# Softplus in the mixer phase rewritten around a log1p correction term, with its scratch slots, semaphores and engine split reworked; dtx moved to GpSimd

A Trainium2 kernel in raw Bass, reviewed for correctness before it was run.

## The reference

~~~python
import numpy as np
import jax
import jax.numpy as jnp
def _softmax(x, axis=-1):
    return jax.nn.softmax(x, axis=axis)
def _gelu(x):
    return jax.nn.gelu(x, approximate=True)
def _silu(x):
    return jax.nn.silu(x)
def _sigmoid(x):
    return jax.nn.sigmoid(x)
def _layernorm(x, axis=-1, eps=1e-05):
    m = jnp.mean(x, axis=axis, keepdims=True)
    v = jnp.var(x, axis=axis, keepdims=True)
    return (x - m) / jnp.sqrt(v + eps)
def _scatter_add(tgt, idx, src, axis=0):
    return tgt.at[idx].add(src)
def _segment_sum(src, seg, n):
    return jax.ops.segment_sum(src, seg, n)
kernel_name = 'mk_seq_postln_d1_jaxref_r2_6e38d6'
def setup_inputs(seed: int=0):
    np.random.seed(seed)
    _w = jnp.asarray
    def _L0_attn_setup():
        import jax, jax.numpy as jnp
        import numpy as np
        def silu(x):
            return x * jax.nn.sigmoid(x)
        key = jax.random.key(seed)
        ks = jax.random.split(key, 9)
        d_model, d_inner, d_state, d_conv, dt_rank = (512, 1024, 16, 4, 64)
        B, L = (2, 512)
        s = 0.02
        return {'hidden_states': jax.random.normal(ks[0], (B, L, d_model), jnp.float32), 'in_proj_w': jax.random.normal(ks[1], (2 * d_inner, d_model), jnp.float32) * s, 'conv_w': jax.random.normal(ks[2], (d_inner, 1, d_conv), jnp.float32) * 0.2, 'conv_b': jax.random.normal(ks[3], (d_inner,), jnp.float32) * 0.1, 'x_proj_w': jax.random.normal(ks[4], (dt_rank + 2 * d_state, d_inner), jnp.float32) * s, 'dt_proj_w': jax.random.normal(ks[5], (d_inner, dt_rank), jnp.float32) * dt_rank ** (-0.5), 'dt_proj_b': jax.random.normal(ks[6], (d_inner,), jnp.float32) - 4.0, 'A_log': jnp.log(jnp.tile(jnp.arange(1.0, d_state + 1.0, dtype=jnp.float32)[None, :], (d_inner, 1))), 'D': jnp.ones((d_inner,), jnp.float32), 'out_proj_w': jax.random.normal(ks[7], (d_model, d_inner), jnp.float32) * s}
    _L0_attn_in = _L0_attn_setup()
    def _L0_ffn_setup():
        import jax, jax.numpy as jnp
        import numpy as np
        EPS = 1e-05
        def _quantize(W):
            gamma = jnp.mean(jnp.abs(W))
            return jnp.clip(jnp.round(W / (gamma + EPS)), -1.0, 1.0)
        key = jax.random.key(seed)
        k_x, k_w1, k_b1, k_w2, k_b2 = jax.random.split(key, 5)
        n_embd = 512
        d_ff = 4 * n_embd
        B, S = (4, 2048)
        bound1 = 1.0 / np.sqrt(n_embd)
        bound2 = 1.0 / np.sqrt(d_ff)
        x = jax.random.normal(k_x, (B, S, n_embd), dtype=jnp.float32)
        W1 = jax.random.uniform(k_w1, (d_ff, n_embd), jnp.float32, -bound1, bound1)
        b1 = jax.random.uniform(k_b1, (d_ff,), jnp.float32, -bound1, bound1)
        W2 = jax.random.uniform(k_w2, (n_embd, d_ff), jnp.float32, -bound2, bound2)
        b2 = jax.random.uniform(k_b2, (n_embd,), jnp.float32, -bound2, bound2)
        return {'x': x, 'W1': W1, 'b1': b1, 'W2': W2, 'b2': b2}
    _L0_ffn_in = _L0_ffn_setup()
    _d = {'L0_attn_hidden_states': _L0_attn_in['hidden_states'], 'L0_attn_in_proj_w': _L0_attn_in['in_proj_w'], 'L0_attn_conv_w': _L0_attn_in['conv_w'], 'L0_attn_conv_b': _L0_attn_in['conv_b'], 'L0_attn_x_proj_w': _L0_attn_in['x_proj_w'], 'L0_attn_dt_proj_w': _L0_attn_in['dt_proj_w'], 'L0_attn_dt_proj_b': _L0_attn_in['dt_proj_b'], 'L0_attn_A_log': _L0_attn_in['A_log'], 'L0_attn_D': _L0_attn_in['D'], 'L0_attn_out_proj_w': _L0_attn_in['out_proj_w'], 'L0_ffn_W1': _L0_ffn_in['W1'], 'L0_ffn_b1': _L0_ffn_in['b1'], 'L0_ffn_W2': _L0_ffn_in['W2'], 'L0_ffn_b2': _L0_ffn_in['b2']}
    _x0 = _d['L0_attn_hidden_states']
    _d['L0_attn_hidden_states'] = jax.random.normal(jax.random.fold_in(jax.random.key(seed), 1), (2, 4096, 512), dtype=_x0.dtype)
    del _x0
    return _d
def reference(L0_attn_hidden_states, L0_attn_in_proj_w, L0_attn_conv_w, L0_attn_conv_b, L0_attn_x_proj_w, L0_attn_dt_proj_w, L0_attn_dt_proj_b, L0_attn_A_log, L0_attn_D, L0_attn_out_proj_w, L0_ffn_W1, L0_ffn_b1, L0_ffn_W2, L0_ffn_b2):
    def _L0_attn_ref(hidden_states, in_proj_w, conv_w, conv_b, x_proj_w, dt_proj_w, dt_proj_b, A_log, D, out_proj_w):
        import jax, jax.numpy as jnp
        import numpy as np
        def silu(x):
            return x * jax.nn.sigmoid(x)
        Bsz, L, _ = hidden_states.shape
        d_inner, d_state = A_log.shape
        dt_rank = dt_proj_w.shape[1]
        K = conv_w.shape[-1]
        xz = jnp.einsum('bld,ed->ble', hidden_states, in_proj_w)
        x, z = (xz[..., :d_inner], xz[..., d_inner:])
        xp = jnp.pad(x, ((0, 0), (K - 1, 0), (0, 0)))
        w = conv_w[:, 0, :]
        x = sum((xp[:, k:k + L, :] * w[:, k] for k in range(K))) + conv_b
        x = silu(x)
        x_dbl = jnp.einsum('bld,ed->ble', x, x_proj_w)
        dt = x_dbl[..., :dt_rank]
        Bm = x_dbl[..., dt_rank:dt_rank + d_state]
        Cm = x_dbl[..., dt_rank + d_state:]
        dt = jax.nn.softplus(jnp.einsum('blr,dr->bld', dt, dt_proj_w) + dt_proj_b)
        A = -jnp.exp(A_log)
        deltaA = jnp.exp(jnp.einsum('bld,dn->bldn', dt, A))
        deltaB_u = jnp.einsum('bld,bln,bld->bldn', dt, Bm, x)
        def step(h, inp):
            dA_t, dBu_t, c_t = inp
            h = dA_t * h + dBu_t
            y_t = jnp.einsum('bdn,bn->bd', h, c_t)
            return (h, y_t)
        h0 = jnp.zeros((Bsz, d_inner, d_state), deltaA.dtype)
        _, ys = jax.lax.scan(step, h0, (deltaA.transpose(1, 0, 2, 3), deltaB_u.transpose(1, 0, 2, 3), Cm.transpose(1, 0, 2)))
        y = ys.transpose(1, 0, 2) + x * D
        y = y * silu(z)
        return jnp.einsum('bld,ed->ble', y, out_proj_w)
    def _L0_ffn_ref(x, W1, b1, W2, b2):
        import jax, jax.numpy as jnp
        import numpy as np
        EPS = 1e-05
        def _quantize(W):
            gamma = jnp.mean(jnp.abs(W))
            return jnp.clip(jnp.round(W / (gamma + EPS)), -1.0, 1.0)
        Wq1 = _quantize(W1)
        Wq2 = _quantize(W2)
        h = jax.nn.relu(jnp.einsum('bsd,fd->bsf', x, Wq1) + b1)
        out = jnp.einsum('bsf,df->bsd', h, Wq2) + b2
        return out
    x = L0_attn_hidden_states
    x = _layernorm(x + _L0_attn_ref(x, L0_attn_in_proj_w, L0_attn_conv_w, L0_attn_conv_b, L0_attn_x_proj_w, L0_attn_dt_proj_w, L0_attn_dt_proj_b, L0_attn_A_log, L0_attn_D, L0_attn_out_proj_w), axis=-1)
    x = _layernorm(x + _L0_ffn_ref(x, L0_ffn_W1, L0_ffn_b1, L0_ffn_W2, L0_ffn_b2), axis=-1)
    return x
_drawn_inputs = setup_inputs
def setup_inputs(seed=0):
    import zlib
    import numpy as np
    out = dict(_drawn_inputs(seed))
    spreads = {'L0_attn_D': (1.0, 0.6)}
    factors = {'L0_attn_in_proj_w': 3.363,
     'L0_attn_conv_w': 3.618,
     'L0_attn_conv_b': 7.094,
     'L0_attn_x_proj_w': 8.0,
     'L0_attn_dt_proj_w': 8.0,
     'L0_attn_dt_proj_b': 8.0,
     'L0_attn_A_log': 8.0,
     'L0_attn_out_proj_w': 3.197,
     'L0_ffn_b1': 41.943,
     'L0_ffn_b2': 64.0}
    for name, (base, spread) in spreads.items():
        noise = np.random.default_rng([zlib.crc32(name.encode()), seed]).standard_normal(out[name].shape)
        drawn = base * np.exp(spread * noise) if base else spread * noise
        out[name] = jnp.asarray(drawn.astype(out[name].dtype))
    for name, factor in factors.items():
        out[name] = (out[name] * factor).astype(out[name].dtype)
    return out
~~~

## The kernel before

This version passed the check below.

Parts that the change does not touch are left out, as marked.

~~~python
from contextlib import ExitStack
import concourse.bass as bass
from concourse import mybir
F32 = mybir.dt.float32
F32R = mybir.dt.float32r
ALU = mybir.AluOpType
ACT = mybir.ActivationFunctionType
AX = mybir.AxisListType
P = 128
BATCH, SEQ, DM = 2, 4096, 512
DI, NS, KC, DTR = 1024, 16, 4, 64
DFF = 2048
TC = 512
CHUNKS = BATCH * SEQ // TC
CPB = SEQ // TC
NB = DI // P
KM = DM // P
TB = TC // P
HB = NB // 2
XD = DTR + 2 * NS
NJ = DFF // P
EPS_LN = 1e-5
EPS_Q = 1e-5
ONE_UP = 1.0 + 2.0 ** -23
STEPS = 2 * NS
class Chunk:
    def __init__(self, i, j, bases=None):
        self.i, self.j, self.par, self.bases = i, j, j % 2, bases
    def count(self, per_chunk, count):
        base = self.bases[per_chunk] if self.bases else self.i * (2 * per_chunk)
        return base + (self.j * per_chunk + count)
    def token(self):
        return self.i * TC + (self.par * SEQ + self.j // 2 * TC)
    def near(self, d):
        return Chunk(self.i, self.j + d, self.bases)
def wait(eng, sem, chunk, per_chunk, count):
    value = chunk.count(per_chunk, count)
    if not isinstance(value, int) or value > 0:
        eng.wait_ge(sem, value)
def walk(eng, body):
# ... lines 41 to 46 left out
KINDS = {"x": NB, "z": NB, "xd": 1, "ct": 1, "dt": NB, "y": NB, "o": TB}
CONV_STEP = 16
SLOTS = {}
# ... lines 50 to 56 left out
DT_AT = {17: (0,), 18: (1, 2), 19: (3, 4), 20: (5, 6), 21: (7,)}
for _s, _tiles in DT_AT.items():
    for _n, _i in enumerate(_tiles):
        SLOTS.setdefault((_s, _n), []).append(("dt", _i, ()))
Z_AT = {22: 2, 23: 3, 24: 4, 25: 5, 26: 6, 28: 7}
for _s, _i in Z_AT.items():
    for _tb in range(TB):
        SLOTS[_s, _tb] = [("z", _i, (_tb,))]
LN_STEP = 23
Z_SILU_STEP = STEPS - 1
SP_STEP = {19 + 2 * q: q for q in range(4)}
CONV_DONE = [(i // 2) * 2 * KC + 2 * (KC - 1) + i % 2 + 1 for i in range(NB)]
RESIDUAL_STEP = {10 + 2 * tb: tb for tb in range(TB)}
def banks():
    order = [("y", i) for i in range(NB)]
    for s in range(STEPS):
        for tb in range(TB):
            for kind, i, _ in SLOTS.get((s, tb), []):
                if (kind, i) not in order:
                    order.append((kind, i))
    return {name: n % 2 for n, name in enumerate(order)}
BANK = banks()
def mixer_phase(nc, x_tm, x_cm, w_in, conv_w, conv_b, w_xp, w_dt, b_dt, a_log, d_skip, w_out, b_rows, x1):
    ctx = ExitStack()
    with ctx:
        def sb(name, shape, dt=F32):
            return ctx.enter_context(nc.sbuf_tensor(name, shape, dt))
        def sem(name):
            return ctx.enter_context(nc.semaphore(name))
# ... lines 86 to 89 left out
        ident = sb("ident", [P, P])
        cw = sb("cw", [P, NB, KC])
        cb = sb("cb", [P, NB])
        bdt = sb("bdt", [P, NB])
        dsk = sb("dsk", [P, NB])
        aneg = sb("aneg", [P, NB, NS])
        minus1 = sb("minus1", [P, 1])
        ones = sb("ones_hb", [P, HB])
        epsln = sb("epsln", [P, 1])
        xt = sb("xt", [P, KM, TC])
        xres = sb("xres", [P, TB, DM])
        xpad = sb("xpad", [P, NB, KC - 1 + TC])
        hist = sb("hist", [P, 2, NB, KC - 1])
        x = sb("x", [P, 2, NB, TC])
        z = sb("z", [P, NB, TC])
        dt = sb("dt", [P, 2, NB, TC])
        dtx = sb("dtx", [P, NB, TC])
        yt = sb("yt", [P, TB, DI])
        bb = sb("bb", [P, 2, TC])
        dbu = sb("dbu", [P, 2, 2, TC])
        h = sb("h", [P, 2, HB, TC])
        carry = sb("carry", [P, 2, NS, NB])
        xdbl = sb("xdbl", [XD, TC])
        ct = sb("ct", [P, 2, TB, XD])
        stats = sb("stats", [P, TB, 6])
        mv = sb("mv", [P, TB, 2])
        lnv = sb("lnv", [P, TB])
        rstd = sb("rstd", [P, TB])
        def quarter(q):
            return slice(2 * q, 2 * q + 2)
        def t2(q):
            return xpad[:, 2 * (q % 2):2 * (q % 2) + 2, KC - 1:]
        def t3(q):
            return xpad[:, HB + 2 * (q % 2):HB + 2 * (q % 2) + 2, KC - 1:]
        G = [ctx.enter_context(nc.psum_tensor(f"gemm{i}", [P, 512], F32)) for i in range(2)]
        DA = [ctx.enter_context(nc.psum_tensor(f"decay{i}", [P, TC], F32)) for i in range(4)]
        HT = [ctx.enter_context(nc.psum_tensor(f"ht{i}", [P, 512], F32)) for i in range(2)]
        weights_in = sem("weights_in")
        alog_in = sem("alog_in")
        win_in = {kind: [sem(f"win_{kind}{i}") for i in range(2)] for kind in "xz"}
# ... lines 130 to 133 left out
        x1_out = sem("x1_out")
        consts_set = sem("consts_set")
        ident_zero = sem("ident_zero")
        ident_set = sem("ident_set")
# ... lines 138 to 143 left out
        hist_saved = sem("hist_saved")
        conv_step = sem("conv_step")
        x_ready = sem("x_ready")
        z_ready = sem("z_ready")
        abs_ready = sem("abs_ready")
        e_ready = sem("e_ready")
        u_ready = sem("u_ready")
        l1_ready = sem("l1_ready")
        l23_ready = sem("l23_ready")
        s1_ready = sem("s1_ready")
        abs2_ready = sem("abs2_ready")
        s_ready = sem("s_ready")
        log1p_ready = sem("log1p_ready")
        dt_ready = sem("dt_ready")
        dtx_ready = sem("dtx_ready")
        decay_ready = sem("decay_ready")
        dbu_ready = sem("dbu_ready")
        scanned = sem("scanned")
        carried = sem("carried")
# ... lines 163 to 171 left out
        N_WEIGHTS = 7
        SCANS = NS * NB
        DBUS = NS * HB
        ADDS = STEPS * TB
# ... lines 176 to 181 left out
        def _(sp):
# ... lines 183 to 185 left out
            def load_win(kind, i):
                block_of = i + (NB if kind == "z" else 0)
                sp.dma_start(win[:, i % 2, :, :], w_in[block_of]).then_inc(win_in[kind][i % 2], 16)
            def load_bb(c, n):
                wait(sp, dbu_ready, c, DBUS, (n - 1) * HB)
                sp.dma_start(bb[:, n % 2, :], b_rows[c.par, n:n + 1, :].to_broadcast([P, TC])).then_inc(bb_in[n % 2], 16)
            def store_b(f):
                wait_read(sp, "xd", f, 0)
                sp.dma_start(b_rows[f.par, :, :], xdbl[DTR:DTR + NS, :]).then_inc(b_out, 16)
            def store_x1(p, token):
                wait(sp, x1_ready, p, 1, 1)
                sp.dma_start(x1[bass.ds(token, TC), :].rearrange("(a p) e -> p a e", p=P), xres[:, :, :])\
                    .then_inc(x1_out, 16)
            def load_x(p, token):
                wait(sp, x1_out, p, 16, 0)
                sp.dma_start(xres[:, :, :], x_tm[bass.ds(token, TC), :].rearrange("(a p) e -> p a e", p=P))\
                    .then_inc(x_in, 16)
            first = Chunk(0, 0)
            load_xt(0, "x")
            load_win("x", 0)
# ... lines 206 to 213 left out
            for i in range(2, NB):
                wait_full(sp, "x", first, i - 2)
                load_win("x", i)
            store_b(first)
            def chunk(c, is_first, is_last):
                p, f = c.near(-1), c.near(1)
                fixed = isinstance(c.i, int)
                tok_c, tok_f, tok_p = (t if fixed else sp.snap(t) for t in (c.token(), f.token(), p.token()))
                if not is_last:
                    if is_first:
                        wait_full(sp, "x", c, NB - 1)
                    else:
                        wait_full(sp, "z", p, NB - 1)
                    load_xt(tok_f, "x")
# ... lines 228 to 231 left out
                load_bb(c, 1)
                if not is_first:
                    load_x(p, tok_p)
                if not is_last:
                    for i in range(2, NB):
                        wait_full(sp, "x", f, i - 2)
# ... lines 238 to 240 left out
                    wait_full(sp, "x", f, NB - 1)
                else:
                    for n in range(2, 5):
                        load_bb(c, n)
# ... lines 245 to 250 left out
                for i in (2, 3):
                    wait_full(sp, "z", c, i - 2)
                    load_win("z", i)
                if not is_last:
                    store_b(f)
                load_bb(c, 10)
# ... lines 257 to 260 left out
                load_bb(c, 15)
                if not is_first:
                    store_x1(p, tok_p)
            walk(sp, chunk)
            last = Chunk(CHUNKS // 2 - 1, 1)
            load_x(last, last.token())
            store_x1(last, last.token())
            wait(sp, x1_out, last, 16, 16)
        @block.gpsimd
        def _(pool):
            nc.gpsimd.memset(ones[:, :], 1.0).then_inc(consts_set, 1)
            nc.gpsimd.memset(minus1[:, :], -1.0).then_inc(consts_set, 1)
            nc.gpsimd.memset(epsln[:, :], EPS_LN).then_inc(consts_set, 1)
            nc.gpsimd.memset(ident[:, :], 0.0).then_inc(ident_zero, 1)
            pool.wait_ge(consts_set, 3)
            pool.wait_ge(ident_zero, 1)
            nc.gpsimd.affine_select(out=ident[:, :], in_=ident[:, :], compare_op=ALU.not_equal, fill=1.0,
                                    base=0, pattern=[[-1, P]], channel_multiplier=1).then_inc(ident_set, 1)
            def gate(p, i):
                if i == 0:
                    wait(pool, z_ready, p, NB, NB)
                wait_read(pool, "y", p, i)
                nc.gpsimd.tensor_tensor(x[:, p.par, i, :], x[:, p.par, i, :], z[:, i, :], ALU.mult).then_inc(gated, 1)
            def save_state(c, s):
                n, hf = s // 2, s % 2
                wait(pool, scanned, c, SCANS, (s + 1) * HB)
                last = h[:, hf, :, TC - 1]
                nc.gpsimd.tensor_tensor(carry[:, c.par, n, hf * HB:(hf + 1) * HB], last, ones[:, :], ALU.mult)\
                    .then_inc(carried, 1)
            def chunk(c, is_first, is_last):
                for s in range(STEPS):
                    n, hf = s // 2, s % 2
                    if s >= 2:
                        save_state(c, s - 2)
                    elif not is_first:
                        save_state(c.near(-1), STEPS - 2 + s)
                    if hf == 0:
                        wait(pool, bb_in[n % 2], c, NS // 2 * 16, (n // 2 + 1) * 16)
                    for q in (2 * hf, 2 * hf + 1):
                        m = n * HB + q
                        if n == 0:
                            wait(pool, dtx_ready, c, 4, q + 1)
                        wait(pool, scanned, c, SCANS, 2 * (m - 1))
                        nc.gpsimd.tensor_tensor(dbu[:, m % 2, :, :], dtx[:, quarter(q), :],
                                                bb[:, n % 2:n % 2 + 1, :].to_broadcast([P, 2, TC]),
                                                ALU.mult).then_inc(dbu_ready, 1)
                    if 1 <= s <= NB and not is_first:
                        gate(c.near(-1), s - 1)
            walk(pool, chunk)
            for i in range(NB):
                gate(Chunk(CHUNKS // 2 - 1, 1), i)
        @block.scalar
        def _(act):
            act.wait_ge(alog_in, 16)
            nc.scalar.activation(aneg[:, :, :], aneg[:, :, :], ACT.Exp).then_inc(a_exp, 1)
            act.wait_ge(weights_in, 16 * N_WEIGHTS)
            act.wait_ge(consts_set, 3)
            act.wait_ge(a_set, 1)
            def decay(c, s, j):
                n, hf = s // 2, s % 2
                k = s * HB + j
                i = hf * HB + j
                if n == 0 and j % 2 == 0:
                    wait(act, dt_ready, c, 4, i // 2 + 1)
                wait(act, scanned, c, SCANS, k - 3)
                nc.scalar.activation(DA[k % 4][:, :], dt[:, c.par, i, :], ACT.Exp, scale=aneg[:, i, n:n + 1])\
                    .then_inc(decay_ready, 1)
            def take_x(f, i):
                wait_full(act, "x", f, i)
                nc.scalar.activation(xpad[:, i, KC - 1:], G[BANK["x", i]][:, :], ACT.Copy).then_inc(read["x"], 1)
            def silu_x(f, blocks):
                for i in blocks:
                    wait(act, conv_step, f, NB * KC, CONV_DONE[i])
                    nc.scalar.activation(x[:, f.par, i, :], x[:, f.par, i, :], ACT.Silu).then_inc(x_ready, 1)
            def take_xd(f):
                wait_full(act, "xd", f, 0)
# ... lines 337 to 342 left out
            def take_dt(f, i):
                wait_full(act, "dt", f, i)
                nc.scalar.activation(dt[:, f.par, i, :], G[BANK["dt", i]][:, :], ACT.Identity, bias=bdt[:, i:i + 1])\
                    .then_inc(read["dt"], 1)
            def softplus_e(f, q):
                if q == 0:
                    wait(act, hist_saved, f, 1, 1)
                wait_read(act, "dt", f, 2 * q + 1)
                nc.scalar.activation(t2(q), dt[:, f.par, quarter(q), :], ACT.Abs).then_inc(abs_ready, 1)
                wait(act, abs_ready, f, 4, q + 1)
                nc.scalar.activation(t2(q), t2(q), ACT.Exp, scale=-1.0).then_inc(e_ready, 1)
            def softplus_ln(f, q):
                wait(act, u_ready, f, 4, q + 1)
                if q >= 2:
                    wait(act, dt_ready, f, 4, q - 1)
                nc.scalar.activation(t3(q), t2(q), ACT.Ln).then_inc(l1_ready, 1)
                wait(act, l1_ready, f, 4, q + 1)
                nc.scalar.activation(t3(q), t3(q), ACT.Ln)
                nc.scalar.activation(t2(q), t2(q), ACT.Ln, bias=minus1[:, :]).then_inc(l23_ready, 1)
            def softplus_abs(f, q):
                wait(act, s1_ready, f, 4, q + 1)
                nc.scalar.activation(t2(q), dt[:, f.par, quarter(q), :], ACT.Abs).then_inc(abs2_ready, 1)
            def softplus_exp(f, q):
                wait(act, s_ready, f, 4, q + 1)
                nc.scalar.activation(t3(q), t3(q), ACT.Exp).then_inc(log1p_ready, 1)
            def take_z(c, i):
                if i == 0:
                    wait(act, gated, c, NB, 0)
                wait_full(act, "z", c, i)
                nc.scalar.activation(z[:, i, :], G[BANK["z", i]][:, :], ACT.Copy).then_inc(read["z"], 1)
            def silu_z(c):
# ... lines 374 to 376 left out
            def norm_scale(p):
                wait(act, mv_ready, p, 1, 1)
                nc.scalar.activation(lnv[:, :], mv[:, :, 1], ACT.Ln, bias=epsln[:, :]).then_inc(lnv_ready, 1)
                wait(act, lnv_ready, p, 1, 1)
                nc.scalar.activation(rstd[:, :], lnv[:, :], ACT.Exp, scale=-0.5).then_inc(rstd_ready, 1)
            first = Chunk(0, 0)
            for i in range(NB):
                take_x(first, i)
            silu_x(first, range(NB))
            take_xd(first)
            take_ct(first)
            for i in range(NB):
                take_dt(first, i)
            for q in range(5):
                if q < 4:
                    softplus_e(first, q)
                    softplus_ln(first, q)
                    softplus_abs(first, q)
                if q:
                    softplus_exp(first, q - 1)
            for j in range(HB):
                decay(first, 0, j)
            def chunk(c, is_first, is_last):
                p, f = c.near(-1), c.near(1)
                for s in range(STEPS):
                    for j in range(HB):
                        if s + 1 < STEPS:
                            decay(c, s + 1, j)
                        elif not is_last:
                            decay(f, 0, j)
                        if j == 1 and not is_last:
                            if s - 1 in SP_STEP:
                                softplus_ln(f, SP_STEP[s - 1])
                        if 1 <= j <= 2 and not is_last:
                            for i in DT_AT.get(s - 1, ())[j - 1:j]:
                                take_dt(f, i)
                        if j == 2 and not is_last:
                            if s - 3 in SP_STEP:
                                softplus_exp(f, SP_STEP[s - 3])
                            if s in SP_STEP:
                                softplus_e(f, SP_STEP[s])
                        if j == 3 and s - 2 in SP_STEP and not is_last:
                            softplus_abs(f, SP_STEP[s - 2])
                    if s == CONV_STEP:
                        for i in range(HB):
                            if i < 2:
                                take_z(c, i)
                            if not is_last:
                                silu_x(f, (2 * i, 2 * i + 1))
                        if not is_last:
                            take_xd(f)
                    if not is_last:
                        if 1 <= s <= NB:
                            take_x(f, s - 1)
                        if s == CONV_STEP + 2:
                            take_ct(f)
                    if s - 1 in Z_AT:
                        take_z(c, Z_AT[s - 1])
                    if s == LN_STEP + 1 and not is_first:
                        norm_scale(p)
                    if s == Z_SILU_STEP:
# ... lines 438 to 441 left out
        def _(dve):
            dve.wait_ge(a_exp, 1)
            nc.vector.tensor_scalar(aneg[:, :, :], aneg[:, :, :], -1.0, None, ALU.mult).then_inc(a_set, 1)
            nc.vector.memset(hist[:, :, :, :], 0.0).then_inc(state_zero, 1)
            nc.vector.memset(carry[:, :, :, :], 0.0).then_inc(state_zero, 1)
            dve.wait_ge(weights_in, 16 * N_WEIGHTS)
            dve.wait_ge(state_zero, 2)
            def conv(f):
                wait(dve, hist_saved, f, 1, -1)
                nc.vector.tensor_copy(xpad[:, :, 0:KC - 1], hist[:, f.par, :, :]).then_inc(hist_put, 1)
                wait_full(dve, "o", f.near(-2), TB - 1)
                wait(dve, hist_put, f, 1, 1)
                for i in range(0, NB, 2):
                    for k in range(KC - 1, -1, -1):
                        for e in (i, i + 1):
                            if k == KC - 1:
                                wait_read(dve, "x", f, e)
                                ins = nc.vector.tensor_scalar(x[:, f.par, e, :], xpad[:, e, k:k + TC], cw[:, e, k:k + 1],
                                                              cb[:, e:e + 1], ALU.mult, ALU.add)
                            else:
                                wait(dve, conv_step, f, NB * KC, i * KC + 2 * (KC - 2 - k) + (e - i) + 1)
                                ins = nc.vector.scalar_tensor_tensor(x[:, f.par, e, :], xpad[:, e, k:k + TC],
                                                                     cw[:, e, k:k + 1], x[:, f.par, e, :],
                                                                     ALU.mult, ALU.add)
                            ins.then_inc(conv_step, 1)
                nc.vector.tensor_copy(hist[:, f.par, :, :], xpad[:, :, TC:]).then_inc(hist_saved, 1)
            def softplus_u(f, q):
                wait(dve, e_ready, f, 4, q + 1)
                nc.vector.tensor_scalar(t2(q), t2(q), 1.0, ONE_UP, ALU.add, ALU.max).then_inc(u_ready, 1)
            def softplus_ratio(f, q):
                wait(dve, l23_ready, f, 4, q + 1)
                nc.vector.tensor_tensor(t3(q), t3(q), t2(q), ALU.subtract).then_inc(s1_ready, 1)
            def softplus_s(f, q):
                wait(dve, abs2_ready, f, 4, q + 1)
                nc.vector.tensor_tensor(t3(q), t3(q), t2(q), ALU.subtract).then_inc(s_ready, 1)
            def softplus_sum(f, q):
                wait(dve, log1p_ready, f, 4, q + 1)
                nc.vector.scalar_tensor_tensor(dt[:, f.par, quarter(q), :], dt[:, f.par, quarter(q), :], 0.0, t3(q),
                                               ALU.max, ALU.add).then_inc(dt_ready, 1)
            def softplus(f, s):
                if s - 2 in SP_STEP:
                    softplus_ratio(f, SP_STEP[s - 2])
                if s - 1 in SP_STEP:
                    softplus_u(f, SP_STEP[s - 1])
                if s - 3 in SP_STEP:
                    softplus_s(f, SP_STEP[s - 3])
            def make_dtx(f, q):
                wait(dve, dt_ready, f, 4, q + 1)
                if q == 0:
                    wait(dve, x_ready, f, NB, NB)
                nc.vector.tensor_tensor(dtx[:, quarter(q), :], dt[:, f.par, quarter(q), :], x[:, f.par, quarter(q), :],
                                        ALU.mult).then_inc(dtx_ready, 1)
            def scan(c, s, j):
                n, hf = s // 2, s % 2
                if j == 0:
                    wait(dve, ht_full, c, ADDS, (s - 1) * TB)
                    wait(dve, carried, c, STEPS, s - 1)
                k = s * HB + j
                i = hf * HB + j
                wait(dve, decay_ready, c, SCANS, k + 1)
                if j % 2 == 0:
                    wait(dve, dbu_ready, c, DBUS, k // 2 + 1)
                nc.vector.tensor_tensor_scan(h[:, hf, j, :], DA[k % 4][:, :], dbu[:, k // 2 % 2, j % 2, :],
                                             carry[:, c.par, n, i:i + 1], ALU.mult, ALU.add).then_inc(scanned, 1)
            def add_to_y(c, s, tb):
                n, hf = s // 2, s % 2
                q = s * TB + tb
                wait(dve, ht_full, c, ADDS, q + 1)
                dst = yt[:, tb, hf * 512:hf * 512 + 512]
                cc = ct[:, c.par, tb, DTR + NS + n:DTR + NS + n + 1]
                if n == 0:
                    ins = nc.vector.tensor_scalar(dst, HT[q % 2][:, :], cc, None, ALU.mult)
                else:
                    wait(dve, y_added, c, ADDS, q - 2 * TB + 1)
                    ins = nc.vector.scalar_tensor_tensor(dst, HT[q % 2][:, :], cc, dst, ALU.mult, ALU.add)
                ins.then_inc(y_added, 1)
            def skip(p, i):
                wait_full(dve, "y", p, i)
                nc.vector.scalar_tensor_tensor(x[:, p.par, i, :], x[:, p.par, i, :], dsk[:, i:i + 1],
                                               G[BANK["y", i]][:, :], ALU.mult, ALU.add).then_inc(read["y"], 1)
            def residual(p, tb):
                if tb == 0:
                    wait(dve, x_in, p, 16, 16)
                wait_full(dve, "o", p, tb)
                nc.vector.tensor_tensor(xres[:, tb, :], G[BANK["o", tb]][:, :], xres[:, tb, :], ALU.add)\
                    .then_inc(read["o"], 1)
            def norm_sums(p):
# ... lines 529 to 536 left out
            def norm_apply(p):
                wait(dve, rstd_ready, p, 1, 1)
                for tb in range(TB):
                    ins = nc.vector.tensor_scalar(xres[:, tb, :], xres[:, tb, :], mv[:, tb, 0:1], rstd[:, tb:tb + 1],
                                                  ALU.subtract, ALU.mult)
                ins.then_inc(x1_ready, 1)
            first = Chunk(0, 0)
            conv(first)
            for q in range(5):
                if q < 4:
                    softplus_u(first, q)
                    softplus_ratio(first, q)
                    softplus_s(first, q)
                if q:
                    softplus_sum(first, q - 1)
                    make_dtx(first, q - 1)
            def chunk(c, is_first, is_last):
                p, f = c.near(-1), c.near(1)
                for s in range(STEPS):
                    for j in range(HB):
                        scan(c, s, j)
                        if s:
                            add_to_y(c, s - 1, j)
                        elif not is_first:
                            add_to_y(p, STEPS - 1, j)
                        if j == 1 and not is_last:
                            softplus(f, s)
                    if not is_first:
                        if s == 0:
                            for i in range(NB):
                                skip(p, i)
                        if s in RESIDUAL_STEP:
                            residual(p, RESIDUAL_STEP[s])
                        if s == LN_STEP:
                            norm_sums(p)
                        if s == LN_STEP + 2:
                            norm_apply(p)
                    if not is_last:
                        if s == CONV_STEP:
                            conv(f)
                        if s - 4 in SP_STEP:
                            softplus_sum(f, SP_STEP[s - 4])
                        if s >= STEPS - 2:
                            for q in range(2 * (s % 2), 2 * (s % 2) + 2):
                                make_dtx(f, q)
            walk(dve, chunk)
            last = Chunk(CHUNKS // 2 - 1, 1)
            for tb in range(TB):
                add_to_y(last, STEPS - 1, tb)
            for i in range(NB):
                skip(last, i)
# ... lines 588 to 592 left out
        def _(pe):
# ... lines 594 to 605 left out
            def x_proj(f, parts, room):
                if 0 in parts:
                    room("xd", f, 0)
                for i in parts:
                    wait(pe, x_ready, f, NB, i + 1)
                    ins = nc.tensor.matmul(G[BANK["xd", 0]][0:XD, :], wxp[:, i, :], x[:, f.par, i, :],
                                           start=(i == 0), stop=(i == NB - 1))
# ... lines 613 to 621 left out
            def dt_proj(f, i, room):
                room("dt", f, i)
                nc.tensor.matmul(G[BANK["dt", i]][:, :], wdt[:, i * P:(i + 1) * P], xdbl[0:DTR, :], start=True,
                                 stop=True).then_inc(full["dt"], 1)
            def transpose_y(p, i, room):
                if i == 0:
# ... lines 628 to 643 left out
            def transpose_h(c, s, tb):
                q = s * TB + tb
                if tb == 0:
                    wait(pe, scanned, c, SCANS, (s + 1) * HB)
                wait(pe, y_added, c, ADDS, q - 1)
                for j in range(HB):
                    ins = nc.tensor.transpose(HT[q % 2][:, j * P:(j + 1) * P], h[:, s % 2, j, tb * P:(tb + 1) * P],
                                              ident[:, :])
                ins.then_inc(ht_full, 1)
            def rooms(held):
                def room(kind, chunk, i):
# ... lines 655 to 657 left out
                    held[bank] = (kind, chunk, i)
                return room
            def last_z(p):
                held = [None, None]
                for i in (NB - 2, NB - 1):
                    held[BANK["z", i]] = ("z", p, i)
                return held
            first = Chunk(0, 0)
            room = prologue = rooms([None, None])
            for i in range(NB):
                in_proj("x", first, i, range(KM), room)
            pe.wait_ge(weights_in, 16 * N_WEIGHTS)
            x_proj(first, range(NB), room)
            transpose_xd(first, room)
            for i in range(NB):
                dt_proj(first, i, room)
            def chunk(c, is_first, is_last):
                p, f = c.near(-1), c.near(1)
                room = prologue if is_first else rooms(last_z(p))
                def slot(s, tb):
                    for kind, i, parts in SLOTS.get((s, tb), ()):
                        if kind == "z":
                            in_proj("z", c, i, parts, room)
                        elif kind == "o":
                            if not is_first:
                                out_proj(p, i, parts, room)
                        elif not is_last:
                            if kind == "x":
                                in_proj("x", f, i, parts, room)
                            elif kind == "xd":
                                x_proj(f, parts, room)
                            elif kind == "ct":
                                transpose_xd(f, room)
                            else:
                                dt_proj(f, i, room)
                if not is_first:
# ... lines 694 to 706 left out
def ffn_phase(nc, x1, w1, b1, w2, b2, out):
    ctx = ExitStack()
    with ctx:
        def sb(name, shape, dt=F32):
            return ctx.enter_context(nc.sbuf_tensor(name, shape, dt))
        def sem(name):
            return ctx.enter_context(nc.semaphore(name))
# ... lines 714 to 734 left out
        XT = [ctx.enter_context(nc.psum_tensor(f"xt_ps{i}", [P, TC], F32)) for i in range(2)]
        HP = [ctx.enter_context(nc.psum_tensor(f"hidden_ps{i}", [P, TC], F32)) for i in range(2)]
        OP = [ctx.enter_context(nc.psum_tensor(f"out_ps{i}", [P, DM], F32)) for i in range(TB)]
# ... lines 738 to 767 left out
        PAIRS = CHUNKS // 2
        @block.sync
        def _(sp):
# ... lines 771 to 775 left out
            sp.dma_start(b2r[:, :], b2.rearrange("(o e) -> o e", o=1).to_broadcast([P, DM])).then_inc(bias_in, 16)
            def load(first, par):
                sp.dma_start(xr[:, par, :, :], x1[bass.ds(first, TC), :].rearrange("(a p) e -> p a e", p=P))\
                    .then_inc(x_in[par], 16)
            def store(it, first, par):
                sp.wait_ge(y_ready, it + 1)
                sp.dma_start(out[bass.ds(first, TC), :].rearrange("(a p) e -> p a e", p=P), xr[:, par, :, :])\
# ... lines 783 to 795 left out
        @block.gpsimd
        def _(pool):
            nc.gpsimd.memset(epsln[:, :], EPS_LN).then_inc(consts_set, 1)
            nc.gpsimd.memset(ones[:, :], 1.0).then_inc(consts_set, 1)
            nc.gpsimd.memset(ident[:, :], 0.0).then_inc(ident_zero, 1)
            pool.wait_ge(ident_zero, 1)
            nc.gpsimd.affine_select(out=ident[:, :], in_=ident[:, :], compare_op=ALU.not_equal, fill=1.0,
                                    base=0, pattern=[[-1, P]], channel_multiplier=1).then_inc(ident_set, 1)
# ... lines 804 to 811 left out
        def _(act):
            act.wait_ge(bias_in, 32)
            act.wait_ge(consts_set, 2)
            def split_hi(it):
                for k in range(KM):
# ... lines 817 to 819 left out
            def chunk(i, it, par, last):
# ... lines 821 to 828 left out
                act.wait_ge(mv_ready, it + 1)
                nc.scalar.activation(lnv[:, :], mv[:, :, 1], ACT.Ln, bias=epsln[:, :]).then_inc(lnv_ready, 1)
                act.wait_ge(lnv_ready, it + 1)
                nc.scalar.activation(rstd[:, :], lnv[:, :], ACT.Exp, scale=-0.5).then_inc(rstd_ready, 1)
            chunk_order(act, chunk)
        @block.vector
        def _(dve):
# ... lines 836 to 844 left out
            dve.wait_ge(thr_step, 1)
            nc.vector.tensor_scalar(thr[:, :, 1], thr[:, :, 0], -1.0, None, ALU.mult).then_inc(thr_step, 1)
            dve.wait_ge(thr_step, 2)
            for w in range(2):
                wq = (w1q if w == 0 else w2q)[:, :, :].rearrange("p a b -> p (a b)")
                for c in range(KM):
# ... lines 851 to 857 left out
                    nc.vector.scalar_tensor_tensor(wq[:, part], raw[:, w, part], thr[:, w, 0:1], below[:, :],
                                                   ALU.is_gt, ALU.subtract).then_inc(quantised, 1)
            def split_lo(it):
                for k in range(KM):
# ... lines 862 to 865 left out
            def chunk(i, it, par, last):
                for j in range(NJ):
# ... lines 868 to 872 left out
                    nc.vector.tensor_tensor(hlo[:, j % 2, :], hr[:, j % 2, :], hhi[:, j % 2, :].bitcast(F32),
                                            ALU.subtract).then_inc(hlo_ready, 1)
                    if j >= 8 and j < 8 + TB:
                        tb = j - 8
# ... lines 877 to 882 left out
                for tb in range(TB):
                    nc.vector.tensor_tensor(xr[:, par, tb, :], OP[tb][:, :], xr[:, par, tb, :], ALU.add).then_inc(added, 1)
                for tb in range(TB):
                    dve.wait_ge(added, it * TB + TB + tb + 1)
# ... lines 887 to 899 left out
        def _(pe):
            pe.wait_ge(consts_set, 2)
            pe.wait_ge(sums_ready, 2)
            nc.tensor.matmul(XT[0][:, 0:2], ones[:, :], sums[:, :], start=True, stop=True).then_inc(total_ready, 1)
# ... lines 904 to 944 left out
def build(nc, x_tm, x_cm, w_in, conv_w, conv_b, w_xp, w_dt, b_dt, a_log, d_skip, w_out, w1, b1, w2, b2, out):
    nc.disable_value_cache = True
    b_rows = nc.dram_tensor("b_rows", [2, NS, TC], F32, kind="Internal").ap()
    x1 = nc.dram_tensor("x1", [BATCH * SEQ, DM], F32, kind="Internal").ap()
    mixer_phase(nc, x_tm, x_cm, w_in, conv_w, conv_b, w_xp, w_dt, b_dt, a_log, d_skip, w_out, b_rows, x1)
    ffn_phase(nc, x1, w1, b1, w2, b2, out)
def kernel(L0_attn_hidden_states, L0_attn_in_proj_w, L0_attn_conv_w, L0_attn_conv_b, L0_attn_x_proj_w,
# ... lines 952 to 976 left out
    args = [nc.dram_tensor(name, a.shape, F32, kind="ExternalInput").ap() for name, a in arrays.items()]
    out = nc.dram_tensor("out", [BATCH * SEQ, DM], F32, kind="ExternalOutput").ap()
# ... lines 979 to 982 left out
~~~

## The change

The change replaces the log-ratio form of log1p, which needed four Ln/Exp passes and a second Abs per quarter, with a compensated form. With e = exp(-|v|) and r = fl(1+e)-1, it uses log1p(e) = e - max(r - ln(1+r), 0). This leaves ScalarE one Abs, one Exp and one Ln per quarter, and moves the subtraction and the dt·x product to GpSimd. Three scratch tiles per quarter rotate through four slots laid over the idle part of `xpad`, so that consecutive quarters overlap.

~~~diff
--- before.py
+++ after.py
@@ -20,9 +20,8 @@
 XD = DTR + 2 * NS
 NJ = DFF // P
 EPS_LN = 1e-5
 EPS_Q = 1e-5
-ONE_UP = 1.0 + 2.0 ** -23
 STEPS = 2 * NS
 class Chunk:
     def __init__(self, i, j, bases=None):
         self.i, self.j, self.par, self.bases = i, j, j % 2, bases
@@ -92,9 +91,8 @@
         cb = sb("cb", [P, NB])
         bdt = sb("bdt", [P, NB])
         dsk = sb("dsk", [P, NB])
         aneg = sb("aneg", [P, NB, NS])
-        minus1 = sb("minus1", [P, 1])
         ones = sb("ones_hb", [P, HB])
         epsln = sb("epsln", [P, 1])
         xt = sb("xt", [P, KM, TC])
         xres = sb("xres", [P, TB, DM])
@@ -116,12 +114,11 @@
         lnv = sb("lnv", [P, TB])
         rstd = sb("rstd", [P, TB])
         def quarter(q):
             return slice(2 * q, 2 * q + 2)
-        def t2(q):
-            return xpad[:, 2 * (q % 2):2 * (q % 2) + 2, KC - 1:]
-        def t3(q):
-            return xpad[:, HB + 2 * (q % 2):HB + 2 * (q % 2) + 2, KC - 1:]
+        def scratch(q, which):
+            slot = (3 * q + which) % 4
+            return xpad[:, 2 * slot:2 * slot + 2, KC - 1:]
         G = [ctx.enter_context(nc.psum_tensor(f"gemm{i}", [P, 512], F32)) for i in range(2)]
         DA = [ctx.enter_context(nc.psum_tensor(f"decay{i}", [P, TC], F32)) for i in range(4)]
         HT = [ctx.enter_context(nc.psum_tensor(f"ht{i}", [P, 512], F32)) for i in range(2)]
         weights_in = sem("weights_in")
@@ -146,14 +143,11 @@
         x_ready = sem("x_ready")
         z_ready = sem("z_ready")
         abs_ready = sem("abs_ready")
         e_ready = sem("e_ready")
-        u_ready = sem("u_ready")
-        l1_ready = sem("l1_ready")
-        l23_ready = sem("l23_ready")
-        s1_ready = sem("s1_ready")
-        abs2_ready = sem("abs2_ready")
-        s_ready = sem("s_ready")
+        rounded_ready = sem("rounded_ready")
+        ln_ready = sem("ln_ready")
+        excess_ready = sem("excess_ready")
         log1p_ready = sem("log1p_ready")
         dt_ready = sem("dt_ready")
         dtx_ready = sem("dtx_ready")
         decay_ready = sem("decay_ready")
@@ -268,27 +262,43 @@
             wait(sp, x1_out, last, 16, 16)
         @block.gpsimd
         def _(pool):
             nc.gpsimd.memset(ones[:, :], 1.0).then_inc(consts_set, 1)
-            nc.gpsimd.memset(minus1[:, :], -1.0).then_inc(consts_set, 1)
             nc.gpsimd.memset(epsln[:, :], EPS_LN).then_inc(consts_set, 1)
             nc.gpsimd.memset(ident[:, :], 0.0).then_inc(ident_zero, 1)
-            pool.wait_ge(consts_set, 3)
+            pool.wait_ge(consts_set, 2)
             pool.wait_ge(ident_zero, 1)
             nc.gpsimd.affine_select(out=ident[:, :], in_=ident[:, :], compare_op=ALU.not_equal, fill=1.0,
                                     base=0, pattern=[[-1, P]], channel_multiplier=1).then_inc(ident_set, 1)
             def gate(p, i):
                 if i == 0:
                     wait(pool, z_ready, p, NB, NB)
                 wait_read(pool, "y", p, i)
                 nc.gpsimd.tensor_tensor(x[:, p.par, i, :], x[:, p.par, i, :], z[:, i, :], ALU.mult).then_inc(gated, 1)
+            def excess(f, q):
+                wait(pool, ln_ready, f, 4, q + 1)
+                nc.gpsimd.tensor_tensor(scratch(q, 2), scratch(q, 1), scratch(q, 2), ALU.subtract)\
+                    .then_inc(excess_ready, 1)
+            def make_dtx(f, q):
+                wait(pool, dbu_ready, f, DBUS, q - HB + 1)
+                wait(pool, dt_ready, f, 4, q + 1)
+                if q == 0:
+                    wait(pool, x_ready, f, NB, NB)
+                nc.gpsimd.tensor_tensor(dtx[:, quarter(q), :], dt[:, f.par, quarter(q), :], x[:, f.par, quarter(q), :],
+                                        ALU.mult).then_inc(dtx_ready, 1)
             def save_state(c, s):
                 n, hf = s // 2, s % 2
                 wait(pool, scanned, c, SCANS, (s + 1) * HB)
                 last = h[:, hf, :, TC - 1]
                 nc.gpsimd.tensor_tensor(carry[:, c.par, n, hf * HB:(hf + 1) * HB], last, ones[:, :], ALU.mult)\
                     .then_inc(carried, 1)
             def chunk(c, is_first, is_last):
+                f = c.near(1)
+                if is_first:
+                    for q in range(4):
+                        excess(c, q)
+                    for q in range(4):
+                        make_dtx(c, q)
                 for s in range(STEPS):
                     n, hf = s // 2, s % 2
                     if s >= 2:
                         save_state(c, s - 2)
@@ -303,8 +313,12 @@
                         wait(pool, scanned, c, SCANS, 2 * (m - 1))
                         nc.gpsimd.tensor_tensor(dbu[:, m % 2, :, :], dtx[:, quarter(q), :],
                                                 bb[:, n % 2:n % 2 + 1, :].to_broadcast([P, 2, TC]),
                                                 ALU.mult).then_inc(dbu_ready, 1)
+                        if n == NS - 1 and not is_last:
+                            make_dtx(f, q)
+                        if q % 2 == 0 and s - 2 in SP_STEP and not is_last:
+                            excess(f, SP_STEP[s - 2])
                     if 1 <= s <= NB and not is_first:
                         gate(c.near(-1), s - 1)
             walk(pool, chunk)
             for i in range(NB):
@@ -313,9 +327,9 @@
         def _(act):
             act.wait_ge(alog_in, 16)
             nc.scalar.activation(aneg[:, :, :], aneg[:, :, :], ACT.Exp).then_inc(a_exp, 1)
             act.wait_ge(weights_in, 16 * N_WEIGHTS)
-            act.wait_ge(consts_set, 3)
+            act.wait_ge(consts_set, 2)
             act.wait_ge(a_set, 1)
             def decay(c, s, j):
                 n, hf = s // 2, s % 2
                 k = s * HB + j
@@ -325,8 +339,10 @@
                 wait(act, scanned, c, SCANS, k - 3)
                 nc.scalar.activation(DA[k % 4][:, :], dt[:, c.par, i, :], ACT.Exp, scale=aneg[:, i, n:n + 1])\
                     .then_inc(decay_ready, 1)
             def take_x(f, i):
+                if i == 0:
+                    wait(act, dt_ready, f, 4, 0)
                 wait_full(act, "x", f, i)
                 nc.scalar.activation(xpad[:, i, KC - 1:], G[BANK["x", i]][:, :], ACT.Copy).then_inc(read["x"], 1)
             def silu_x(f, blocks):
                 for i in blocks:
@@ -346,26 +362,17 @@
                     .then_inc(read["dt"], 1)
             def softplus_e(f, q):
                 if q == 0:
                     wait(act, hist_saved, f, 1, 1)
+                else:
+                    wait(act, dt_ready, f, 4, q - 1)
                 wait_read(act, "dt", f, 2 * q + 1)
-                nc.scalar.activation(t2(q), dt[:, f.par, quarter(q), :], ACT.Abs).then_inc(abs_ready, 1)
+                nc.scalar.activation(scratch(q, 0), dt[:, f.par, quarter(q), :], ACT.Abs).then_inc(abs_ready, 1)
                 wait(act, abs_ready, f, 4, q + 1)
-                nc.scalar.activation(t2(q), t2(q), ACT.Exp, scale=-1.0).then_inc(e_ready, 1)
+                nc.scalar.activation(scratch(q, 0), scratch(q, 0), ACT.Exp, scale=-1.0).then_inc(e_ready, 1)
             def softplus_ln(f, q):
-                wait(act, u_ready, f, 4, q + 1)
-                if q >= 2:
-                    wait(act, dt_ready, f, 4, q - 1)
-                nc.scalar.activation(t3(q), t2(q), ACT.Ln).then_inc(l1_ready, 1)
-                wait(act, l1_ready, f, 4, q + 1)
-                nc.scalar.activation(t3(q), t3(q), ACT.Ln)
-                nc.scalar.activation(t2(q), t2(q), ACT.Ln, bias=minus1[:, :]).then_inc(l23_ready, 1)
-            def softplus_abs(f, q):
-                wait(act, s1_ready, f, 4, q + 1)
-                nc.scalar.activation(t2(q), dt[:, f.par, quarter(q), :], ACT.Abs).then_inc(abs2_ready, 1)
-            def softplus_exp(f, q):
-                wait(act, s_ready, f, 4, q + 1)
-                nc.scalar.activation(t3(q), t3(q), ACT.Exp).then_inc(log1p_ready, 1)
+                wait(act, rounded_ready, f, 4, q + 1)
+                nc.scalar.activation(scratch(q, 2), scratch(q, 1), ACT.Ln, bias=1.0).then_inc(ln_ready, 1)
             def take_z(c, i):
                 if i == 0:
                     wait(act, gated, c, NB, 0)
                 wait_full(act, "z", c, i)
@@ -386,15 +393,11 @@
             take_xd(first)
             take_ct(first)
             for i in range(NB):
                 take_dt(first, i)
-            for q in range(5):
-                if q < 4:
-                    softplus_e(first, q)
-                    softplus_ln(first, q)
-                    softplus_abs(first, q)
-                if q:
-                    softplus_exp(first, q - 1)
+            for q in range(4):
+                softplus_e(first, q)
+                softplus_ln(first, q)
             for j in range(HB):
                 decay(first, 0, j)
             def chunk(c, is_first, is_last):
                 p, f = c.near(-1), c.near(1)
@@ -410,14 +413,10 @@
                         if 1 <= j <= 2 and not is_last:
                             for i in DT_AT.get(s - 1, ())[j - 1:j]:
                                 take_dt(f, i)
                         if j == 2 and not is_last:
-                            if s - 3 in SP_STEP:
-                                softplus_exp(f, SP_STEP[s - 3])
                             if s in SP_STEP:
                                 softplus_e(f, SP_STEP[s])
-                        if j == 3 and s - 2 in SP_STEP and not is_last:
-                            softplus_abs(f, SP_STEP[s - 2])
                     if s == CONV_STEP:
                         for i in range(HB):
                             if i < 2:
                                 take_z(c, i)
@@ -464,34 +463,19 @@
                                                                      cw[:, e, k:k + 1], x[:, f.par, e, :],
                                                                      ALU.mult, ALU.add)
                             ins.then_inc(conv_step, 1)
                 nc.vector.tensor_copy(hist[:, f.par, :, :], xpad[:, :, TC:]).then_inc(hist_saved, 1)
-            def softplus_u(f, q):
+            def softplus_rounded(f, q):
                 wait(dve, e_ready, f, 4, q + 1)
-                nc.vector.tensor_scalar(t2(q), t2(q), 1.0, ONE_UP, ALU.add, ALU.max).then_inc(u_ready, 1)
-            def softplus_ratio(f, q):
-                wait(dve, l23_ready, f, 4, q + 1)
-                nc.vector.tensor_tensor(t3(q), t3(q), t2(q), ALU.subtract).then_inc(s1_ready, 1)
-            def softplus_s(f, q):
-                wait(dve, abs2_ready, f, 4, q + 1)
-                nc.vector.tensor_tensor(t3(q), t3(q), t2(q), ALU.subtract).then_inc(s_ready, 1)
+                nc.vector.tensor_scalar(scratch(q, 1), scratch(q, 0), 1.0, -1.0, ALU.add, ALU.add)\
+                    .then_inc(rounded_ready, 1)
             def softplus_sum(f, q):
+                wait(dve, excess_ready, f, 4, q + 1)
+                nc.vector.scalar_tensor_tensor(scratch(q, 0), scratch(q, 2), 0.0, scratch(q, 0), ALU.max, ALU.subtract)\
+                    .then_inc(log1p_ready, 1)
                 wait(dve, log1p_ready, f, 4, q + 1)
-                nc.vector.scalar_tensor_tensor(dt[:, f.par, quarter(q), :], dt[:, f.par, quarter(q), :], 0.0, t3(q),
-                                               ALU.max, ALU.add).then_inc(dt_ready, 1)
-            def softplus(f, s):
-                if s - 2 in SP_STEP:
-                    softplus_ratio(f, SP_STEP[s - 2])
-                if s - 1 in SP_STEP:
-                    softplus_u(f, SP_STEP[s - 1])
-                if s - 3 in SP_STEP:
-                    softplus_s(f, SP_STEP[s - 3])
-            def make_dtx(f, q):
-                wait(dve, dt_ready, f, 4, q + 1)
-                if q == 0:
-                    wait(dve, x_ready, f, NB, NB)
-                nc.vector.tensor_tensor(dtx[:, quarter(q), :], dt[:, f.par, quarter(q), :], x[:, f.par, quarter(q), :],
-                                        ALU.mult).then_inc(dtx_ready, 1)
+                nc.vector.scalar_tensor_tensor(dt[:, f.par, quarter(q), :], dt[:, f.par, quarter(q), :], 0.0,
+                                               scratch(q, 0), ALU.max, ALU.subtract).then_inc(dt_ready, 1)
             def scan(c, s, j):
                 n, hf = s // 2, s % 2
                 if j == 0:
                     wait(dve, ht_full, c, ADDS, (s - 1) * TB)
@@ -541,16 +525,11 @@
                                                   ALU.subtract, ALU.mult)
                 ins.then_inc(x1_ready, 1)
             first = Chunk(0, 0)
             conv(first)
-            for q in range(5):
-                if q < 4:
-                    softplus_u(first, q)
-                    softplus_ratio(first, q)
-                    softplus_s(first, q)
-                if q:
-                    softplus_sum(first, q - 1)
-                    make_dtx(first, q - 1)
+            for q in range(4):
+                softplus_rounded(first, q)
+                softplus_sum(first, q)
             def chunk(c, is_first, is_last):
                 p, f = c.near(-1), c.near(1)
                 for s in range(STEPS):
                     for j in range(HB):
@@ -559,9 +538,12 @@
                             add_to_y(c, s - 1, j)
                         elif not is_first:
                             add_to_y(p, STEPS - 1, j)
                         if j == 1 and not is_last:
-                            softplus(f, s)
+                            if s - 3 in SP_STEP:
+                                softplus_sum(f, SP_STEP[s - 3])
+                            if s - 1 in SP_STEP:
+                                softplus_rounded(f, SP_STEP[s - 1])
                     if not is_first:
                         if s == 0:
                             for i in range(NB):
                                 skip(p, i)
@@ -573,13 +555,8 @@
                             norm_apply(p)
                     if not is_last:
                         if s == CONV_STEP:
                             conv(f)
-                        if s - 4 in SP_STEP:
-                            softplus_sum(f, SP_STEP[s - 4])
-                        if s >= STEPS - 2:
-                            for q in range(2 * (s % 2), 2 * (s % 2) + 2):
-                                make_dtx(f, q)
             walk(dve, chunk)
             last = Chunk(CHUNKS // 2 - 1, 1)
             for tb in range(TB):
                 add_to_y(last, STEPS - 1, tb)
~~~

## The check

The check is the build for the chip, then a run in the instruction-level simulator with its race detector on. The run must end, and the outputs must be finite and agree with the reference within bounds. The ways it can end:

A. it passes
B. a data race: two accesses to the same memory (SBUF, PSUM or DRAM) that nothing orders, a PSUM bank conflict among them
C. a semaphore race: a wait that different increments can meet, or an increment or clear that is not ordered with a wait and can change what the wait sees
D. deadlock or hang: instructions wait on each other for ever, whether the build finds the cycle, the simulator stops, or the run times out
E. NaN or inf turns up in an output or on the way
F. wrong values: finite, but they differ from the reference by more than the check allows
G. a read of memory that was never written or still holds another tile's data, or an access out of bounds
H. the build refuses the kernel: no space, an operand or instruction that the hardware rules do not allow, or a check of the builder such as low-precision accumulation
I. the chip stops the program with an error

## The review, before the run

**Scratch slots (most risk).** `slot = (3 * q + which) % 4` gives, as (e, r, ln):
- q0: 0, 1, 2
- q1: 3, 0, 1
- q2: 2, 3, 0
- q3: 1, 2, 3

Each reuse:
- e(2) on slot 2 and e(3) on slot 1 replace ln(0) and ln(1), last read in `softplus_sum`. `wait(act, dt_ready, f, 4, q - 1)` asks for 1 and 2. Closed.
- ln(q) takes r(q-1)'s slot, last read by Pool `excess(q-1)`. `softplus_sum(q-1)` waits `excess_ready` and stands before `softplus_rounded(q)` on VectorE, both in the prologue and at s = 22, 24, 26. ScalarE then waits `rounded_ready`. Closed by the chain.
- r(q) takes e(q-1)'s slot. Its last reader is the second instruction of `softplus_sum(q-1)`, directly ahead on VectorE. `e_ready` does not cover it; only program order does. This is a write after a read on one in-order engine, not a read of a fresh result. It is the least trusted place.
- e(0) waits `hist_saved`, so conv has finished with `xpad`. e(1) on slot 3 follows it.
- `take_x` waits `dt_ready` at f's base, so all four quarters of the previous chunk are finished before `xpad` is refilled.
- Columns 0 to KC-2 are outside every slot.

**Read after write.** Abs to Exp is guarded by `abs_ready`, and the two halves of `softplus_sum` by `log1p_ready`. `excess` waits `ln_ready`, which implies `rounded_ready`. All closed.

**dtx on Pool.** The last dbu of quarter q has m = 60+q, so the needed count is base(c)+61+q. The code asks for base(c)+64+q-3, which is the same. It is at most zero for the first chunk and is skipped. Reads of dt and x wait `dt_ready` q+1 and `x_ready` 8. The dbu at n = 0 waits `dtx_ready`. Later writers of x and dt (`skip`, `conv`, `take_dt`) come after scans or matmuls that depend on these Pool instructions.

**Counts.** `rounded_ready`, `ln_ready`, `excess_ready`, `log1p_ready`, `dt_ready` and `dtx_ready` each rise four times per chunk. `excess` fires at s = 21, 23, 25, 27, where hf = 1, so `q % 2 == 0` holds once (q = 2). `make_dtx(f, q)` fires at s = 30 and 31, four times. `consts_set` has two increments, and both visible waits were lowered to 2. Every per-chunk size was already in use in `wait`.

**Deadlock.**
- Pool `excess(0)` at s = 21 needs ScalarE's Ln at s = 20, j = 1. That needs VectorE `softplus_rounded(0)` at s = 20, j = 1, which uses dbu 40, already issued.
- `softplus_sum(0)` at s = 22 finds `excess(0)` done, because dbu 43 follows it on Pool.
- ScalarE e(q) at s = 19+2q needs the sum from VectorE step 18+2q, already passed given its `scanned` wait.
- `make_dtx` at s = 31 needs the last sum from s = 28.
- The prologue runs in order on all three engines, and Pool starts with `excess(c, q)`.

No cycle.

**Numerics.** The final expression is max(v,0) - (max(r - ln(1+r), 0) - e), which is correct. For e below half an ulp of 1, r = 0 and the result is e, with full relative accuracy. This matters because dt biases sit near -32 and A reaches n^8. At e = 1e-4 the correction is 5e-9 with error near 1e-11. Ln's argument lies in [1, 2], so there is no NaN or inf. The form depends on fp32 rounding between the two adds of `tensor_scalar`; VectorE computes in fp32 according to the Trainium skill's "VectorE: DVE Perf Modes".

**Build.** `bias=1.0` replaces an explicit tile. GpSimd touches SBUF only. Memory use shrinks.

**Same-engine ordering.** The Trainium skill's "VectorE: DVE Perf Modes" reports read-after-write hazards between unsynchronised Vector instructions, not write-after-read. `softplus_rounded` starts after the preceding read has streamed, so a race report there is possible but unlikely.

A 0.71, B 0.12, C 0.01, D 0.04, E 0.01, F 0.05, G 0.01, H 0.04, I 0.01

Forecast: A

## The result

The version failed with a data race.

~~~text
RaceCondition: Single-core race (core 0)
WRITE(xpad) without proper synchronization with prior op READ(xpad) which is DVE instruction #40, but this WRITE is only synchronized with DVE instructions through #39.
Prior Instruction I-5849 : DVE TensorScalarPtr wait:S[log1p_ready]>=1 out=[dt.float32@dt_set:[[8192, 128], [1, 1024]]] in=[dt.float32@dt_set:[[8192, 128], [1, 1024]], 0, dt.float32@xpad_set+3:[[4120, 128], [515, 2], [1, 512]]] op0=AluOpType.max reverse0=False op1=AluOpType.subtract reverse1=False apply_transpose=False is_tensor_scalar_addr=False is_scalar_tensor_tensor=True is_tensor_tensor_scan=False negate_second_output=False  update:S[dt_ready]++1
Current Instruction I-5851 : DVE TensorScalarPtr wait:S[e_ready]>=2 out=[dt.float32@xpad_set+3:[[4120, 128], [515, 2], [1, 512]]] in=[dt.float32@xpad_set+3093:[[4120, 128], [515, 2], [1, 512]], 1, -1] op0=AluOpType.add reverse0=False op1=AluOpType.add reverse1=False apply_transpose=False is_tensor_scalar_addr=False is_scalar_tensor_tensor=False is_tensor_tensor_scan=False negate_second_output=False  update:S[rounded_ready]++1
~~~

## The repair

A later version passed the same check. Against the failing version:

~~~diff
--- before.py
+++ after.py
@@ -459,18 +459,19 @@
                                                               cb[:, e:e + 1], ALU.mult, ALU.add)
                             else:
                                 wait(dve, conv_step, f, NB * KC, i * KC + 2 * (KC - 2 - k) + (e - i) + 1)
                                 ins = nc.vector.scalar_tensor_tensor(x[:, f.par, e, :], xpad[:, e, k:k + TC],
                                                                      cw[:, e, k:k + 1], x[:, f.par, e, :],
                                                                      ALU.mult, ALU.add)
                             ins.then_inc(conv_step, 1)
                 nc.vector.tensor_copy(hist[:, f.par, :, :], xpad[:, :, TC:]).then_inc(hist_saved, 1)
             def softplus_rounded(f, q):
+                wait(dve, dt_ready, f, 4, q)
                 wait(dve, e_ready, f, 4, q + 1)
                 nc.vector.tensor_scalar(scratch(q, 1), scratch(q, 0), 1.0, -1.0, ALU.add, ALU.add)\
                     .then_inc(rounded_ready, 1)
             def softplus_sum(f, q):
                 wait(dve, excess_ready, f, 4, q + 1)
                 nc.vector.scalar_tensor_tensor(scratch(q, 0), scratch(q, 2), 0.0, scratch(q, 0), ALU.max, ALU.subtract)\
                     .then_inc(log1p_ready, 1)
                 wait(dve, log1p_ready, f, 4, q + 1)
                 nc.vector.scalar_tensor_tensor(dt[:, f.par, quarter(q), :], dt[:, f.par, quarter(q), :], 0.0,
~~~

## Why

The three scratch tiles of a quarter rotate through four slots by `slot = (3 * q + which) % 4`. The rounded tile of quarter q, `scratch(q, 1)`, has slot (3q+1) mod 4. The exponential tile of the quarter before, `scratch(q - 1, 0)`, has slot (3q-3) mod 4, which is the same slot. So every `softplus_rounded(f, q)` with q of at least 1 writes over a tile that the previous quarter used.

The last reader of that tile is the second instruction of `softplus_sum(f, q - 1)`. It reads `scratch(q, 0)` in that call, writes `dt`, and increments `dt_ready`. On VectorE `softplus_rounded` of the next quarter follows it directly, in the prologue loop and again at j == 1 of a step.

The only wait between that read and the new write is `wait(dve, e_ready, f, 4, q + 1)`, on a ScalarE increment. ScalarE's `softplus_e` waits `wait(act, dt_ready, f, 4, q - 1)`, but ordering the new write needs `dt_ready` at q. The chain is one short for every quarter after the first. At q = 1 of the first chunk the waited value is zero, so `wait` emits nothing.

The message fits this trip:
- A row of `xpad` has 8 · 515 = 4120 elements.
- The current instruction writes at offset 3, which is slot 0. It reads at 3093 = 3 + 6 · 515, which is slot 3, and waits `e_ready` >= 2. That is `softplus_rounded(first, 1)`.
- The prior instruction waits `log1p_ready` >= 1, reads slot 0 and increments `dt_ready`. That is the second half of `softplus_sum(first, 0)`.

Counting VectorE compute instructions from one: 3 for setup, 1 `hist` copy, 32 conv steps, 1 copy back, 1 rounded, 2 for the sum. The second half of the sum is #40. `wait(dve, log1p_ready, f, 4, q + 1)` had established that #39 was complete, and nothing waited for #40. This is why the checker says "only synchronized with DVE instructions through #39". It does not take VectorE's program order as proof that the earlier read has finished.

The version before the change had no such reuse. VectorE's `softplus_u` worked in place on `t2(q)`, and `t3(q)`, read by the old `softplus_sum`, was next written by ScalarE behind its own `dt_ready` wait.

The repair is one line: `wait(dve, dt_ready, f, 4, q)`. The count for q is met only when the second half of `softplus_sum(f, q - 1)` has completed, and that instruction is the reader. It therefore orders the write after the read for q = 1, 2 and 3, in every chunk. This is a real dependency, not a way to silence the check. It cannot deadlock, because the increment comes from an instruction ahead of the wait on the same engine. At q = 0 it adds nothing needed: there `softplus_e` waits `hist_saved`, which already closes the reuse after conv.

The move of `dtx` to GpSimd, the `excess` instruction, `bias=1.0`, the lowered `consts_set` counts and the new formula are not themselves the fault. They stand unchanged in the version that passed.

The message reports one pair. That q = 2 and 3 and the later chunks would race in the same way follows from the code and is not shown by a run.

## On a chip

Nothing shown settles whether a chip would return wrong values. The Trainium skill's "VectorE: DVE Perf Modes" measures stale reads after writes between unsynchronised Vector instructions and says that a next op that is not held starts earlier, but it measures no write after a read such as this one. The fault shown is the checker's objection to an order that no semaphore guarantees.

## The review in hindsight

The review found the exact pair, slot and engine: "r(q) takes e(q-1)'s slot. Its last reader is the second instruction of `softplus_sum(q-1)`". It noted that "`e_ready` does not cover it; only program order does" and called this the least trusted place. It still gave B 0.12 and forecast A, so it named the cause and chose another letter.

The step that went wrong is the conclusion drawn from "This is a write after a read on one in-order engine, not a read of a fresh result". The statement is true, but the review took program order on VectorE as likely to satisfy the race detector. The closing claim, "`softplus_rounded` starts after the preceding read has streamed", is not settled by the page it cited. That page says that the next op does not start until the pipe empties, but also that an unheld next instruction starts earlier, and its silence on writes after reads is not a clearance.

The code invited more suspicion. It already waits on VectorE's own semaphores between VectorE instructions, with `conv_step`, `hist_put`, `y_added` and `log1p_ready`, though each of these guards a read after a write. Comparing counts confirms that no semaphore covers it: the reuse needs `dt_ready` at q, while the only chain supplies q - 1, and zero at q = 1. Every other slot reuse that the review listed was closed by a wait; this one alone was not.

## What to carry to other kernels

When scratch tiles begin to rotate through shared slots, list for each write the earlier readers of that slot on every engine and its earlier writer, and name the semaphore that each increments. Do this also when the two instructions are on the same engine, since this checker reported a write after a read between two neighbouring VectorE instructions. Then compare the count needed with the count the writer has actually waited for, directly or through another engine; here the chain was one short.
